# A change to a kernel

A Trainium2 kernel in raw Bass. Each change is traced through the code before it is run; then its result is given, and at the end why.

## The inputs

From the reference program:

~~~python
kernel_name = 'mk_gnn_ffn_d1_gnn_r8_481e9d'
~~~

The reference program's inputs, by name, type and shape:

~~~text
x: float32 [12500, 256]
src: int32 [200000]
dst: int32 [200000]
edge_weight: float32 [200000]
L0_gnn_W1: float32 [256, 256]
L0_gnn_b1: float32 [256]
L0_gnn_W2: float32 [256, 256]
L0_gnn_b2: float32 [256]
L0_ffn_W1: float32 [256, 1024]
L0_ffn_b1: float32 [1024]
L0_ffn_Wg: float32 [1024, 8]
L0_ffn_bg: float32 [8]
L0_ffn_Wd: float32 [8, 1024, 256]
L0_ffn_bd: float32 [8, 256]
~~~

## The kernel

This version passes the check below. Parts that the changes do not touch are left out, as marked.

~~~python
import concourse.bass as bass
from concourse import mybir
from contextlib import ExitStack
P = 128
def bass_gnn_then_routed_ffn(
    nc: bass.Bass,
    x: bass.AP,
    src: bass.AP,
    dst: bass.AP,
    edge_weight: bass.AP,
    gnn_W1: bass.AP,
    gnn_b1: bass.AP,
# ... lines 13 to 21 left out
):
    f32, i32, i16 = mybir.dt.float32, mybir.dt.int32, mybir.dt.int16
    ALU, ACT, AX = mybir.AluOpType, mybir.ActivationFunctionType, mybir.AxisListType
    N, C = x.shape
    E = dst.shape[0]
    HID = ffn_W1.shape[1]
    NX = ffn_Wg.shape[1]
    KC = C // P
    KH = HID // P
    T = 4
    GE = T * P
    W = 96
    SLOTS = 8
    HALF = SLOTS // 2
    ITERS = -(-E // (GE * SLOTS))
    NG = ITERS * SLOTS
    NH = NG // HALF
    NB = -(-N // P)
    LAST = N - (NB - 1) * P
    NPAD = NB * P
    LEAD = 3
    DEPTH = 5
    AGG = NPAD + W
    GCH = -(-NG // P)
    AHEAD = 4
    TBL = NG + AHEAD * HALF
    FULL_ROWS = E // GE
    LAST_EDGES = E - FULL_ROWS * GE
    BODY = (GCH - 1) * P
    TAILG = NG - BODY
    NT = NB + NX - 1
    QB = 4
    RING = 2 * QB
# ... lines 55 to 58 left out
    PG = P + NX
    PERB = 512 // PG
    FUSED = 2 * PERB
# ... lines 62 to 75 stand in the diff
    ctx = ExitStack()
    with ctx:
        def sb(name, shape, dt=f32):
            return ctx.enter_context(nc.sbuf_tensor(name, shape, dt))
        def ps(name, shape):
            return ctx.enter_context(nc.psum_tensor(name, shape, f32))
        def sem(name):
            return ctx.enter_context(nc.semaphore(name))
        aggT = sb("aggT", [P, KC, AGG])
        rows = sb("rows", [P, SLOTS, T, C])
        tdst = sb("tdst", [P, T, TBL])
        twgt = sb("twgt", [P, T, TBL])
        tsrc = sb("tsrc", [P, T, TBL], i16)
        idx = sb("idx", [P, AHEAD, HALF, T], i32)
        S = sb("S", [P, HALF, T, W])
        Sov = sb("Sov", [P, T, W])
# ... lines 92 to 98 left out
        identg = sb("identg", [P, KH, PG])
        b1col = sb("b1col", [P, KH])
        brow = sb("brow", [P, 2 * C + NX])
        zb = sb("zb", [P, C])
        ident = sb("ident", [P, P])
# ... lines 104 to 114 stand in the diff
        zexp = sb("zexp", [P, C])
        work = sb("work", [P, 16 * C])
        HT = work[:, 0:HID].rearrange("p (k n) -> p k n", k=KH)
        hid = work[:, HID:2 * HID].rearrange("p (k n) -> p k n", k=KH)
        payh = work[:, 2 * HID:3 * HID]
        w0 = 3 * HID
# ... lines 121 to 131 stand in the diff
        iota_w, tnum = iota_p[:, 0:W], iota_p[:, 0:NT]
        node = sb("node", [P, NB])
        lists = sb("lists", [P, 2, NT])
# ... lines 135 to 141 left out
        rdst_i, rsrc_i, rwgt, rdst, rsrc, rrel = table(0, i32), table(1, i32), table(2), table(3), table(4), table(5)
# ... lines 143 to 170 left out
        pB = ps("pB", [P, 1024])
        pC = ps("pC", [P, 1024])
        pOV = pZ[:, C:C + KC * W]
# ... lines 174 to 177 left out
        def group_sum(u):
            at = u % 2 * C
            return pA[:, u // 2, at:at + KC * W]
        block = ctx.enter_context(nc.Block())
        s_held = {e.engine: sem(f"held_{n}") for n, e in
                  (("sync", nc.sync), ("pool", nc.gpsimd), ("dve", nc.vector), ("act", nc.scalar))}
# ... lines 184 to 208 stand in the diff
        s_gath = [[sem(f"rows_gathered_{l}_{i}") for i in range(SLOTS)] for l in range(2)]
        s_S = [sem(f"S_ready_{l}") for l in range(2)]
        s_mm = [sem(f"group_multiplied_{l}") for l in range(2)]
        s_add = [sem(f"group_added_{l}") for l in range(2)]
        s_ovS = [sem(f"overflow_S_ready_{l}") for l in range(2)]
        s_ovmm = [sem(f"overflow_multiplied_{l}") for l in range(2)]
        s_ovadd = [sem(f"overflow_added_{l}") for l in range(2)]
# ... lines 216 to 224 left out
        s_h1st = sem("h1_stored")
# ... lines 226 to 234 left out
        s_hb = sem("hidden_biased")
        s_gelu = sem("hidden_activated")
# ... lines 237 to 264 left out
        def need(eng, semaphore, value):
            if isinstance(value, int) and value < 1:
                return
            eng.wait_ge(semaphore, value)
        def hold(eng, semaphore, value):
            if isinstance(value, int) and value < 1:
                return
            eng.wait_ge(semaphore, value)
            if not isinstance(value, int):
                eng.sem_inc(s_held[eng.engine], 1)
        class Steps:
            def __init__(self, eng, semaphore):
                self.eng, self.sem, self.base, self.n = eng, semaphore, 0, 0
            def then(self, ins, own=False):
                self.n += 1
                ins.then_inc(self.sem, 1)
                (hold if own else need)(self.eng, self.sem, self.base + self.n)
# ... lines 282 to 284 left out
        def runs(eng, count):
            yield 0
            with eng.Fori(1, count - 1) as i:
                yield i
            yield count - 1
# ... lines 290 to 293 left out
        def half_flags(eng, h):
            v = eng.value_load(regs[0:1, bass.ds(h, 1), 0], min_val=0, max_val=(1 << 17) - 1)
            return v >> 16, (v >> 8) & 255, v & 255
        def overflow_windows(eng, g):
            ws = eng.value_load(wins[0:1, bass.ds(g, 1), 0], min_val=0, max_val=NG * P)
            we = eng.value_load(wins[0:1, bass.ds(g, 1), 1], min_val=0, max_val=NG * P)
            return ws, we
        def ticks(eng, start, end, tick):
            with eng.If(start < end):
                with eng.Fori(start, end) as j:
                    tick(nc.s_assert_within(j, 0, NB - 1, skip_runtime_bounds_check_because=
# ... lines 305 to 346 stand in the diff
            for at, frm in ((0, gnn_b1), (C, gnn_b2), (2 * C, ffn_bg)):
                n = frm.shape[0]
                sp.dma_start(brow[:, at:at + n], frm.rearrange("(a n) -> a n", a=1).to_broadcast([P, n]))\
# ... lines 350 to 352 left out
            sp.sem_inc(s_free[0], 1)
# ... lines 354 to 398 left out
        def _(pool):
# ... lines 400 to 407 left out
            pool.affine_select(out=flip[:, :], in_=ones[:, :], compare_op=ALU.is_equal, fill=0.0, base=-(P - 1),
                               pattern=[[1, P]], channel_multiplier=1).then_inc(s_const, 1)
            pool.affine_select(out=upto[:, :], in_=zeros[:, 0, :], compare_op=ALU.is_gt, fill=-1.0, base=0,
                               pattern=[[1, P]], channel_multiplier=-1).then_inc(s_const, 1)
            for t in (tdst, twgt, tsrc):
                pool.memset(t[:, :, NG:TBL], 0.0).then_inc(s_tbl_clear, 1)
            for to, pattern, base, per_lane in ((woff, [[W, KWIN + 1]], 0, 0),
                                                (prefer, [[-1, NX]], NX, 0), (iota_p, [[1, P]], 0, 0),
# ... lines 416 to 449 stand in the diff
                hold(pool, s_ids, t + 1)
                pool.indirect_dma_start(payx[:, q, :], None, pay_d,
                                        bass.IndirectOffsetOnAxis(ids[:, r:r + 1], 0)).then_inc(s_pg[q], 16)
            def scatter(t, q, r):
                hold(pool, s_o, t + 3)
                pool.indirect_dma_start(out, bass.IndirectOffsetOnAxis(ids[:, r:r + 1], 0), obuf[:, q, :],
                                        None, bounds_check=N - 1, oob_is_err=False).then_inc(s_out[q], 16)
# ... lines 457 to 466 left out
        def _(act):
            def copy_table(n):
                c = n % GCH
# ... lines 470 to 502 stand in the diff
                hold(act, s_z[layer], j + 1)
                act.activation(stage[:, :, :], aggT[:, :, block_of(j)],
                               ACT.Copy).then_inc(s_stage[layer], 1)
            def exponent(layer, j):
                act.wait_ge(s_zb[layer], j + 2)
                act.wait_ge(s_elu[layer], j + 1)
                act.activation(zneg[:, :], zb[:, :], ACT.Relu, scale=-1.0).then_inc(s_zneg[layer], 1)
                act.wait_ge(s_zneg[layer], j + 1)
                act.activation(zexp[:, :], zneg[:, :], ACT.Exp, scale=-1.0).then_inc(s_zexp[layer], 1)
            def tick1(j, h):
                if flows(0, j):
                    stage_block(0, j, h)
                exponent(0, j)
                if flows(0, j):
                    hold(act, s_stage[0], j + 2)
                    act.activation(aggT[:, :, block_of(j)], zeros[:, :, :], ACT.Copy).then_inc(s_blkclear, 1)
            def tick2(j, h):
# ... lines 520 to 531 left out
                act.activation(payh[:, FUSED * P:], pT[:, C:C + (KH - FUSED) * P], ACT.Copy).then_inc(s_payc, 1)
                if flows(4, j):
                    act.wait_ge(s_hb, j + 2)
                    act.wait_ge(s_log, j + 2)
# ... lines 536 to 544 stand in the diff
                        ticks(act, start, end, lambda j: (tick1, tick2)[layer](j, h))
                _, start, end = half_flags(act, NH)
# ... lines 547 to 553 left out
            GATE, NUM = per_node(4), per_node(12)
# ... lines 555 to 564 left out
            def copy_half(t, b2):
                act.wait_ge(s_eT, t + 1)
                act.wait_ge(s_y, t + 1)
                act.activation(HTx[:, b2, 0:KH // 2, :],
                               (pB, pC)[b2][:, 0:512].rearrange("p (k n) -> p k n", k=KH // 2),
                               ACT.Copy).then_inc(s_eTa, 1)
# ... lines 571 to 574 left out
        @block.vector
        def _(dve):
# ... lines 577 to 600 stand in the diff
                tc.then(v.tensor_scalar(Qi, Di, 5, None, ALU.arith_shift_right))
                tc.then(v.tensor_copy(Q, Qi))
                tc.then(v.tensor_scalar(D, Q, 21846.0, None, ALU.mult))
# ... lines 604 to 653 stand in the diff
            tc.then(v.tensor_copy(NVf[:, 0:NG], pROW[1]))
            tc.then(v.tensor_scalar(HIr[:, 0:NG], NVf[:, 0:NG], float(W), float(W - 1), ALU.mult, ALU.add))
# ... lines 656 to 662 left out
            for r in range(2):
                pair = regs[0:1, 0:NH, 1 + r]
# ... lines 665 to 669 left out
            tc.then(v.tensor_reduce(A[:, 0:NH], HIr[:, 0:NG].rearrange("o (h g) -> o h g", g=HALF),
                                    axis=AX.X, op=ALU.max))
# ... lines 672 to 674 left out
                A, B, d = B, A, 2 * d
            tc.then(v.tensor_copy(R[:, 0:NH], A[:, 1:NH + 1]))
# ... lines 677 to 682 stand in the diff
            tc.then(v.tensor_tensor(FL, INC4[:, :, HALF - 1], STA4[:, :, 0], ALU.subtract))
            tc.then(v.tensor_scalar(FL, FL, 1.0, 65536.0, ALU.min, ALU.mult))
            tc.then(v.memset(FLX[:, NH:NH + 1], 0.0))
            tc.then(v.tensor_tensor(FLX[:, 1:NH + 1], FLX[:, 1:NH + 1], A[:, 0:NH], ALU.add))
# ... lines 687 to 693 stand in the diff
            for sm in (s_zb[0], s_zb[1], s_xn2, s_hb, s_elu[0], s_elu[1], s_var2, s_xTc, s_lg):
                dve.sem_inc(sm, 1)
            dve.sem_inc(s_o, 2)
            dve.wait_ge(s_const, NCONST)
            dve.wait_ge(s_tcopied, 3 * GCH)
            dve.wait_ge(s_tbl_clear, 3)
            dve.wait_ge(s_regs, 1)
            dve.wait_ge(s_aggclear, 2)
            def build_S(layer, g, half):
                dve.wait_ge(s_mm[layer], g + (SLOTS - HALF + 1))
                for t in range(T):
                    last = v.tensor_scalar(S[:, half, t, :], iota_w[:, :], tdst[:, t, bass.ds(g, 1)],
                                           twgt[:, t, bass.ds(g, 1)], ALU.is_equal, ALU.mult)
                last.then_inc(s_S[layer], 1)
# ... lines 708 to 725 left out
            def bases_of(h, u):
                pair = dve.value_load(regs[0:1, bass.ds(h, 1), 1 + u // 2], min_val=0,
                                      max_val=(1 << 2 * PACK) - 1)
                return [nc.s_assert_within(one, 0, N - 1, skip_runtime_bounds_check_because=
                                           "a dst is below the number of nodes")
                        for one in (pair & ((1 << PACK) - 1), pair >> PACK)]
            def wide_groups(layer, h):
                hold(dve, s_add[layer], HALF * h + HALF)
                for u in range(0, HALF, 2):
# ... lines 735 to 751 stand in the diff
                dve.wait_ge(s_elu[layer], j + 1)
                v.tensor_tensor(zb[:, :], pZ[:, 0:C], brow[:, layer * C:(layer + 1) * C], ALU.add)\
                 .then_inc(s_zb[layer], 1)
            def elu(layer, j, to):
                dve.wait_ge(s_zexp[layer], j + 2)
                v.tensor_scalar(zexp[:, :], zexp[:, :], -1.0, None, ALU.add).then_inc(s_eln[layer], 1)
# ... lines 758 to 762 left out
            def tick1(j):
                z_biased(0, j)
                elu(0, j, hout).then_inc(s_elu[0], 1)
# ... lines 766 to 775 left out
            def tick2(j):
# ... lines 777 to 796 left out
                if flows(1, j):
# ... lines 798 to 800 left out
                    v.tensor_tensor(x1, zb[:, :], xb, ALU.add).then_inc(s_elu[1], 1)
                    dve.wait_ge(s_elu[1], j + 2)
                    bc.then(v.bn_stats(bstat[:, :], x1), own=True)
                    v.bn_aggr(bmv[:, :], bstat[:, :]).then_inc(s_var2, 1)
            for layer in range(2):
                if layer:
                    dve.wait_ge(s_blkclear, NB)
                    dve.wait_ge(s_w, 8 * 16)
                    for s in range(SLOTS):
                        dve.wait_ge(s_gath[0][s], 16 * T * ITERS)
                    for at in range(AHEAD):
                        stage_idx(layer, at, at)
                    tc.then(v.memset(pC[:, :], 0.0))
# ... lines 814 to 827 stand in the diff
                if layer == 0:
                    tick1(NB)
# ... lines 830 to 833 left out
            dve.wait_ge(s_lg, NB + DEPTH + 2)
            dve.wait_ge(s_mm[1], NG + SLOTS)
            lg = LG[:, 0:NB, :]
            DL, EX, SC, OH, CNT, INC, PL = (gate(n) for n in range(7))
            MX, EM, SM, RS, GATE, SMX, VAL, AT, FARV, PLACE, TIL, LAN, NUM = (per_node(n) for n in range(13))
# ... lines 839 to 858 left out
            HB = NB // 2
# ... lines 860 to 939 left out
            dve.wait_ge(s_out[0], 16 * (NT // QB))
            output(NT - 1, 0)
        @block.tensor
        def _(pe):
            mm = nc.tensor.matmul
# ... lines 945 to 950 stand in the diff
                at = NG - c * P - cnt
                for to, vector in zip(pROW, (gvec(0), gvec(3))):
# ... lines 953 to 971 stand in the diff
            for sm in (s_xT, s_hT, s_z[0], s_z[1], s_log, s_hback):
                pe.sem_inc(sm, 1)
            pe.sem_inc(s_y, 2)
            def products(slot, Sx, to, semaphore):
                for k in range(KC):
                    for t in range(T):
                        last = mm(to[:, k * W:(k + 1) * W], rows[:, slot, t, k * P:(k + 1) * P], Sx[:, t, :],
                                  start=(t == 0), stop=(t == T - 1))
                last.then_inc(semaphore, 1)
# ... lines 981 to 987 left out
            def tick1(j):
                z_part(0, j)
            def tick2(j):
# ... lines 991 to 1007 left out
                if flows(3, j):
                    pe.wait_ge(s_hb, j + 2)
                    for m in range(KH):
                        for k in range(KC):
                            last = mm(pB[:, m * P:(m + 1) * P], w1[:, k, m * P:(m + 1) * P], xnT[:, k, :],
                                      start=(k == 0), stop=(k == KC - 1))
                    last.then_inc(s_hT, 1)
                if flows(0, j):
                    z_part(1, j)
                if flows(2, j):
                    pe.wait_ge(s_xn2, j + 2)
                    pe.wait_ge(s_payc, j + 2)
# ... lines 1020 to 1055 stand in the diff
            pe.wait_ge(s_payc, NB + DEPTH + 1)
            pe.wait_ge(s_hb, NB + 5)
            HB = NB // 2
            for to, what in ((pB, upto), (pC, ones)):
                for n in range(2):
                    last = mm(to[:, n * 512:n * 512 + HB * NX], what[:, :],
# ... lines 1062 to 1115 left out
~~~

## The check

Each version is built for the chip and then run in the instruction-level simulator with its race detector on. The run must end, and the outputs must be finite and agree with the reference within bounds. A version can fail by a data race, a semaphore race, a deadlock, NaN or inf, wrong values, a read of memory that it has not written, or a refusal by the build. The simulator fills memory that was never written with NaN and refuses most reads of bytes that still belong to an earlier tile.

## Change 1, to the kernel above

~~~diff
--- before.py
+++ after.py
@@ -62,14 +62,16 @@
     EPS = 1e-5
     PACK = 14
     KWIN = (N - 1) // W
-    LNC = NB // T
-    LNI = LNC // SLOTS
-    LNB = 4
-    LTAIL = NB - LNC * T
+    LNT = 7
+    LNR = LNT * P
+    LNC = NB // LNT
+    RAWI = LNC // 2
+    LNSHORT = LNC * LNR - N
     assert NH - 1 + LEAD >= NB
     assert SLOTS == 2 * HALF and HALF == 4 and NB < 256 and NPAD < (1 << PACK)
     assert NB % (2 * LB) == 0 and C + (KH - FUSED) * P <= 512 and 0 < TAILG <= 32 and FULL_ROWS > BODY
-    assert LNC == LNI * SLOTS and SLOTS % LNB == 0 and 3 * GCH <= LNC and LTAIL == 2 and NT % RING == 1 and NH < P
+    assert NB == LNC * LNT and LNC == 2 * RAWI and RAWI % 2 == 1 and LNC == 14 and NT % RING == 1 and NH < P
+    assert ITERS % 2 == 1 and ITERS > RAWI + 2
     xn_d = nc.dram_tensor("xn_scratch", [N, C], f32, kind="Internal").ap()
     h1_d = nc.dram_tensor("h1_scratch", [NPAD, C], f32, kind="Internal").ap()
     pay_d = nc.dram_tensor("pay_scratch", [NPAD, PAY], f32, kind="Internal").ap()
@@ -104,11 +106,6 @@
         flip = sb("flip", [P, P])
         ones = sb("ones", [P, P])
         upto = sb("upto", [P, P])
-        stats = sb("stats", [P, LNB, T, 6])
-        mv = sb("mv", [P, LNB, T, 2])
-        std = sb("std", [P, LNB, T])
-        rstd = sb("rstd", [P, LNB, T])
-        nmr = sb("nmr", [P, LNB, T])
         zeros = sb("zeros", [P, KC, P])
         stage = sb("stage", [P, KC, P])
         zneg = sb("zneg", [P, C])
@@ -121,11 +118,29 @@
         xnT = work[:, w0:w0 + C].rearrange("p (k n) -> p k n", k=KC)
         xn2, x1, xb = (work[:, w0 + C * n:w0 + C * (n + 1)] for n in (1, 2, 3))
         hout = payh[:, 0:C]
+        xc = [work[:, at:at + LNT * C].rearrange("p (t c) -> p t c", t=LNT) for at in (0, 2 * HID + C)]
+        assert LNT * C <= 2 * HID and 2 * HID + C + LNT * C <= 16 * C
         bstat = sb("bstat", [P, 6])
         bmv = sb("bmv", [P, 2])
         bstd = sb("bstd", [P, 2])
         lgpart = sb("lgpart", [P, 2, NX])
         LG = sb("LG", [P, NB + DEPTH + 1, NX])
+        lgflat = LG[:, :, :].rearrange("p b e -> p (b e)")
+        lg0 = 0
+        def of_logits(*shape):
+            nonlocal lg0
+            n = 1
+            for d in shape:
+                n *= d
+            lg0 += n
+            assert lg0 <= (NB + DEPTH + 1) * NX
+            return lgflat[:, lg0 - n:lg0]
+        stats = of_logits(SLOTS, T, 6).rearrange("p (s t k) -> p s t k", s=SLOTS, t=T)
+        mv = of_logits(SLOTS, T, 2).rearrange("p (s t k) -> p s t k", s=SLOTS, t=T)
+        std, rstd, nmr = (of_logits(SLOTS, T).rearrange("p (s t) -> p s t", s=SLOTS) for _ in range(3))
+        xstats = of_logits(LNT, 6).rearrange("p (t k) -> p t k", t=LNT)
+        xmv = of_logits(LNT, 2).rearrange("p (t k) -> p t k", t=LNT)
+        xstd, xrstd, xnmr = (of_logits(LNT) for _ in range(3))
         epsc = sb("epsc", [P, 1])
         prefer = sb("prefer", [P, NX])
         iota_p = sb("iota_p", [P, P])
@@ -184,25 +199,31 @@
         s_const = sem("constants_ready")
         NCONST = 10
         s_rows_clear = sem("edge_rows_padded")
-        s_rows = sem("edge_rows_loaded")
+        s_rows = [sem(f"edge_rows_loaded_{n}") for n in ("src", "dst", "weight")]
         s_w = sem("weights_loaded")
         s_tchain = sem("dve_table_step")
         s_float = sem("edge_rows_float")
+        s_rel = sem("edge_rows_relative")
         s_tT = sem("table_transposed")
         s_tcopied = sem("table_copied")
         s_gvec = sem("group_vectors_ready")
         s_grow = sem("group_rows_ready")
         s_regs = sem("register_table_ready")
         s_tbl_clear = sem("tables_cleared")
-        s_xin = [sem(f"x_loaded_{i}") for i in range(SLOTS)]
-        s_xst = [sem(f"xn_stored_{i}") for i in range(SLOTS)]
-        s_ln = sem("dve_layernorm_step")
-        s_var = sem("variance_ready")
-        s_std = sem("std_ready")
-        s_nmr = sem("layernorm_scales_ready")
-        s_nd = sem("normalised_by_dve")
-        s_na = sem("normalised_by_act")
-        s_np = sem("normalised_by_pool")
+        s_st = sem("row_statistics_taken")
+        s_var = sem("row_variance_ready")
+        s_std = sem("row_std_ready")
+        s_rstd = sem("row_rstd_ready")
+        s_nmr = sem("row_scales_ready")
+        s_na = sem("rows_normalised")
+        s_xin = sem("x_chunk_loaded")
+        s_xs = sem("x_chunk_statistics_taken")
+        s_xvar = sem("x_chunk_variance_ready")
+        s_xstd = sem("x_chunk_std_ready")
+        s_xrstd = sem("x_chunk_rstd_ready")
+        s_xnmr = sem("x_chunk_scales_ready")
+        s_xna = sem("x_chunk_normalised")
+        s_xst = sem("x_chunk_stored")
         s_aggclear = sem("aggT_cleared")
         s_blkclear = sem("aggT_block_cleared")
         s_idx = [sem(f"indices_staged_{l}") for l in range(2)]
@@ -305,42 +326,22 @@
                                             "the table's last end is the number of blocks"))
         @block.sync
         def _(sp):
-            def x_chunk(c):
-                return x[bass.ds(c * (T * P), T * P), :].rearrange("(p t) f -> p t f", t=T)
-            def xn_chunk(c):
-                return xn_d[bass.ds(c * (T * P), T * P), :].rearrange("(p t) f -> p t f", t=T)
-            XAHEAD = SLOTS - 2
-            for c in range(4):
-                sp.dma_start(rows[:, c, :, :], x_chunk(c)).then_inc(s_xin[c], 16)
+            tables = ((rsrc_i, src, s_rows[0]), (rdst_i, dst, s_rows[1]), (rwgt, edge_weight, s_rows[2]))
+            def body(to, frm, done):
+                sp.dma_start(to[:, 0:GCH - 1, :],
+                             frm[0:BODY * GE].rearrange("(c p e) -> p c e", p=P, e=GE)).then_inc(done, 16)
+            def tail(to, frm, done):
+                sp.dma_start(to[0:FULL_ROWS - BODY, GCH - 1, :],
+                             frm[BODY * GE:FULL_ROWS * GE].rearrange("(p e) -> p e", e=GE)).then_inc(done, 16)
+                sp.dma_start(to[FULL_ROWS - BODY:FULL_ROWS - BODY + 1, GCH - 1, 0:LAST_EDGES],
+                             frm[FULL_ROWS * GE:E].rearrange("(a e) -> a e", a=1)).then_inc(done, 16)
+            body(*tables[0])
+            body(*tables[1])
             sp.wait_ge(s_rows_clear, 3)
-            for to, frm in ((rdst_i, dst), (rsrc_i, src), (rwgt, edge_weight)):
-                sp.dma_start(to[:, 0:GCH - 1, :],
-                             frm[0:BODY * GE].rearrange("(c p e) -> p c e", p=P, e=GE)).then_inc(s_rows, 16)
-                sp.dma_start(to[0:FULL_ROWS - BODY, GCH - 1, :],
-                             frm[BODY * GE:FULL_ROWS * GE].rearrange("(p e) -> p e", e=GE)).then_inc(s_rows, 16)
-                sp.dma_start(to[FULL_ROWS - BODY:FULL_ROWS - BODY + 1, GCH - 1, 0:LAST_EDGES],
-                             frm[FULL_ROWS * GE:E].rearrange("(a e) -> a e", a=1)).then_inc(s_rows, 16)
-            for c in range(4, XAHEAD):
-                sp.dma_start(rows[:, c, :, :], x_chunk(c)).then_inc(s_xin[c], 16)
-            for i in runs(sp, LNI):
-                for s in range(SLOTS):
-                    c = SLOTS * i + s
-                    to = (s + XAHEAD) % SLOTS
-                    if not isinstance(i, int) or c + XAHEAD <= LNC:
-                        need(sp, s_xst[to], 16 * (i + 1 if s >= 2 else i))
-                        if isinstance(i, int) and c + XAHEAD == LNC:
-                            sp.dma_start(rows[:, to, 0, :], x[LNC * T * P:(NB - 1) * P, :]).then_inc(s_xin[to], 16)
-                            sp.dma_start(rows[0:LAST, to, 1, :], x[(NB - 1) * P:N, :]).then_inc(s_xin[to], 16)
-                        else:
-                            sp.dma_start(rows[:, to, :, :], x_chunk(c + XAHEAD)).then_inc(s_xin[to], 16)
-                    sp.wait_ge(s_nd, c + 1)
-                    sp.wait_ge(s_na, c + 1)
-                    sp.wait_ge(s_np, c + 1)
-                    sp.dma_start(xn_chunk(c), rows[:, s, :, :]).then_inc(s_xst[s], 16)
-            sp.wait_ge(s_nd, LNC + 1)
-            sp.wait_ge(s_na, LNC + 1)
-            sp.dma_start(xn_d[LNC * T * P:(NB - 1) * P, :], rows[:, 0, 0, :]).then_inc(s_xst[0], 16)
-            sp.dma_start(xn_d[(NB - 1) * P:N, :], rows[0:LAST, 0, 1, :]).then_inc(s_xst[0], 16)
+            tail(*tables[0])
+            tail(*tables[1])
+            body(*tables[2])
+            tail(*tables[2])
             for to, frm in ((wg1, gnn_W1), (wg2, gnn_W2), (w1, ffn_W1),
                             (identg[:, :, P:PG], ffn_Wg)):
                 sp.dma_start(to[:, :, :], frm.rearrange("(k p) n -> p k n", p=P)).then_inc(s_w, 16)
@@ -416,34 +417,36 @@
                                                 (node, [[P, NB]], 0, 1)):
                 pool.iota(to[:, :], pattern, base=base, channel_multiplier=per_lane,
                           allow_small_or_imprecise_dtypes=True).then_inc(s_const, 1)
-            for i in runs(pool, LNI):
-                for s in range(SLOTS):
-                    c = SLOTS * i + s
-                    hold(pool, s_nmr, c + 1)
-                    pool.tensor_scalar(rows[:, s, T - 1, :], rows[:, s, T - 1, :], mv[:, s % LNB, T - 1, 0:1],
-                                       rstd[:, s % LNB, T - 1:T], ALU.subtract, ALU.mult).then_inc(s_np, 1)
-            for layer, source in ((0, xn_d), (1, h1_d)):
-                if layer == 0:
-                    pool.wait_ge(s_xst[0], 16 * (LNI + 2))
-                    for s in range(1, SLOTS):
-                        pool.wait_ge(s_xst[s], 16 * LNI)
-                else:
-                    pool.wait_ge(s_h1st, 16 * NB)
-                def iteration(i, par):
-                    for s in range(SLOTS):
-                        g = SLOTS * i + s
-                        if s % HALF == 0:
-                            hold(pool, s_idx[layer], 2 * i + s // HALF + 1)
-                        hold(pool, s_mm[layer], g + 1)
-                        for t in range(T):
-                            at = idx[:, 2 * par + s // HALF, s % HALF, t:t + 1]
-                            pool.indirect_dma_start(rows[:, s, t, :], None, source,
-                                                    bass.IndirectOffsetOnAxis(at, 0))\
-                                .then_inc(s_gath[layer][s], 16)
-                with pool.Fori(0, ITERS // 2) as q:
-                    for par in range(2):
-                        iteration(2 * q + par, par)
-                iteration(ITERS - 1, (ITERS - 1) % 2)
+            def gathers(layer, source, i, par, half):
+                for u in range(HALF):
+                    s = half * HALF + u
+                    if u == 0:
+                        hold(pool, s_idx[layer], 2 * i + half + 1)
+                    hold(pool, s_mm[layer], SLOTS * i + s + 1)
+                    for t in range(T):
+                        at = idx[:, 2 * par + half, u, t:t + 1]
+                        pool.indirect_dma_start(rows[:, s, t, :], None, source,
+                                                bass.IndirectOffsetOnAxis(at, 0))\
+                            .then_inc(s_gath[layer][s], 16)
+            def iteration(layer, source, i, par):
+                for half in range(2):
+                    gathers(layer, source, i, par, half)
+            with pool.Fori(0, RAWI // 2) as q:
+                for par in range(2):
+                    iteration(0, x, 2 * q + par, par)
+            iteration(0, x, RAWI - 1, (RAWI - 1) % 2)
+            gathers(0, x, RAWI, RAWI % 2, 0)
+            pool.wait_ge(s_xst, 16 * LNC + 1)
+            gathers(0, xn_d, RAWI, RAWI % 2, 1)
+            with pool.Fori((RAWI + 1) // 2, ITERS // 2) as q:
+                for par in range(2):
+                    iteration(0, xn_d, 2 * q + par, par)
+            iteration(0, xn_d, ITERS - 1, (ITERS - 1) % 2)
+            pool.wait_ge(s_h1st, 16 * NB)
+            with pool.Fori(0, ITERS // 2) as q:
+                for par in range(2):
+                    iteration(1, h1_d, 2 * q + par, par)
+            iteration(1, h1_d, ITERS - 1, (ITERS - 1) % 2)
             pool.wait_ge(s_payst, 16 * NB)
             pool.wait_ge(s_x1st, 16 * NB)
             def gather(t, q, r):
@@ -470,33 +473,15 @@
                 cnt = P if c < GCH - 1 else TAILG
                 act.wait_ge(s_tT, n + 1)
                 at = NG - c * P - cnt
-                act.activation((tdst, tsrc, twgt)[n // GCH][:, :, at:at + cnt],
+                act.activation((tsrc, tdst, twgt)[n // GCH][:, :, at:at + cnt],
                                pB[:, (n % 2) * 512:(n % 2 + 1) * 512].rearrange("p (t g) -> p t g", t=T)[:, :, 0:cnt],
                                ACT.Copy).then_inc(s_tcopied, 1)
-            def root(c, par, n):
-                act.wait_ge(s_var, c + 1)
-                act.activation(std[:, par, 0:n], mv[:, par, 0:n, 1], ACT.Sqrt, bias=epsc[:, :]).then_inc(s_std, 1)
-            def normalise(c, slot, par, n):
-                act.wait_ge(s_nmr, c + 1)
-                for t in range(1, max(n - 1, 2)):
-                    last = act.activation(rows[:, slot, t, :], rows[:, slot, t, :], ACT.Identity,
-                                          bias=nmr[:, par, t:t + 1], scale=rstd[:, par, t:t + 1])
-                last.then_inc(s_na, 1)
-            for i in runs(act, LNI):
-                for s in range(SLOTS):
-                    c = SLOTS * i + s
-                    root(c, s % LNB, T)
-                    if isinstance(c, int) and c >= LNC - 3 * GCH:
-                        copy_table(c - (LNC - 3 * GCH))
-                    if not (isinstance(c, int) and c == 0):
-                        normalise(c - 1, (s - 1) % SLOTS, (s - 1) % LNB, T)
-            root(LNC, 0, LTAIL)
-            normalise(LNC - 1, SLOTS - 1, LNB - 1, T)
-            normalise(LNC, 0, 0, LTAIL)
-            act.wait_ge(s_tcopied, 3 * GCH)
+            for n in range(3 * GCH):
+                copy_table(n)
             act.wait_ge(s_const, NCONST)
             act.wait_ge(s_grow, 1)
-            act.activation(aggT[:, 1, :], zeros[:, 0, 0:1].to_broadcast([P, AGG]), ACT.Copy).then_inc(s_aggclear, 1)
+            act.wait_ge(s_tcopied, 3 * GCH)
+            act.activation(aggT[:, 0, :], zeros[:, 0, 0:1].to_broadcast([P, AGG]), ACT.Copy).then_inc(s_aggclear, 1)
             act.wait_ge(s_regs, 1)
             def stage_block(layer, j, h):
                 act.wait_ge(s_add[layer], HALF * h + HALF)
@@ -536,9 +521,59 @@
                     act.activation(HT, hid, ACT.Gelu).then_inc(s_gelu, 1)
             for sm in (s_stage[0], s_zexp[0], s_stage[1], s_zexp[1], s_std2, s_gelu, s_payc):
                 act.sem_inc(sm, 1)
+            def chunk_rows(c):
+                at = c * LNR - ((c + 3) >> 4) * LNSHORT - ((c + 2) >> 4) * LNR
+                return bass.ds(at if isinstance(c, int) else nc.s_assert_within(
+                    at, 0, N - LNR, skip_runtime_bounds_check_because="the last chunk ends at the last row"), LNR)
+            def load_chunk(c, buf):
+                act.dma_start(xc[buf], x[chunk_rows(c), :].rearrange("(p t) f -> p t f", t=LNT)).then_inc(s_xin, 16)
+            def row_root(pair, s):
+                act.wait_ge(s_var, pair + 1)
+                act.activation(std[:, s:s + 2, :], mv[:, s:s + 2, :, 1], ACT.Sqrt, bias=epsc[:, :]).then_inc(s_std, 1)
+            def row_normalise(pair, s):
+                act.wait_ge(s_nmr, pair + 1)
+                for n in range(2):
+                    for t in range(T):
+                        last = act.activation(rows[:, s + n, t, :], rows[:, s + n, t, :], ACT.Identity,
+                                              bias=nmr[:, s + n, t:t + 1], scale=rstd[:, s + n, t:t + 1])
+                    last.then_inc(s_na, 1)
+            def chunk_root(c):
+                act.wait_ge(s_xvar, c + 1)
+                act.activation(xstd[:, :], xmv[:, :, 1], ACT.Sqrt, bias=epsc[:, :]).then_inc(s_xstd, 1)
+            def chunk_normalise(c, buf):
+                act.wait_ge(s_xnmr, c + 1)
+                for t in range(LNT):
+                    last = act.activation(xc[buf][:, t, :], xc[buf][:, t, :], ACT.Identity,
+                                          bias=xnmr[:, t:t + 1], scale=xrstd[:, t:t + 1])
+                last.then_inc(s_xna, 1)
+            def chunk_store(c, buf):
+                hold(act, s_xna, c + 1)
+                hold(act, s_xst, 16 * c + 1)
+                act.dma_start(xn_d[chunk_rows(c), :].rearrange("(p t) f -> p t f", t=LNT), xc[buf])\
+                   .then_inc(s_xst, 16)
+            load_chunk(0, 0)
+            act.sem_inc(s_xst, 1)
+            for pair in range(HALF // 2):
+                row_root(pair, 2 * pair)
+            for pair in range(HALF // 2):
+                row_normalise(pair, 2 * pair)
+            with act.Fori(0, RAWI) as i:
+                for half in range(2):
+                    h = 2 * i + half
+                    _, start, end = half_flags(act, h)
+                    ticks(act, start, end, lambda j: tick1(j, h))
+                    ahead = (1 - half) * HALF
+                    row_root(2 * h + 2, ahead)
+                    row_normalise(2 * h + 2, ahead)
+                    chunk_root(h)
+                    row_root(2 * h + 3, ahead + 2)
+                    row_normalise(2 * h + 3, ahead + 2)
+                    chunk_normalise(h, half)
+                    chunk_store(h, half)
+                    load_chunk(h + 1, 1 - half)
             act.preload_act_table(ACT.Exp)
             for layer in range(2):
-                with act.Fori(0, ITERS) as i:
+                with act.Fori(0 if layer else RAWI, ITERS) as i:
                     for half in range(2):
                         h = 2 * i + half
                         _, start, end = half_flags(act, h)
@@ -577,24 +612,34 @@
             v = nc.vector
             tc = Steps(dve, s_tchain)
             tc.then(v.memset(epsc[:, :], EPS))
-            dve.wait_ge(s_const, 4)
-            v.tensor_copy(identg[:, :, 0:P], ident[:, :].unsqueeze(1).to_broadcast([P, KH, P])).then_inc(s_const, 1)
+            v.memset(aggT[:, 1, :], 0.0).then_inc(s_aggclear, 1)
+            def stage_idx(layer, h, at):
+                to = idx[:, bass.ds(at, 1), :, :].rearrange("p a g t -> p (a g) t")
+                v.tensor_copy(to, tsrc[:, :, bass.ds(h * HALF, HALF)].rearrange("p t g -> p g t"))\
+                 .then_inc(s_idx[layer], 1)
             def tables():
-                dve.wait_ge(s_rows, 9 * 16)
                 parts = ((P, slice(0, GCH - 1)), (TAILG, slice(GCH - 1, GCH)))
+                dve.wait_ge(s_rows[0], 3 * 16)
                 for n, c in parts:
                     v.tensor_copy(rsrc[0:n, c, :], rsrc_i[0:n, c, :]).then_inc(s_float, 1)
+                dve.wait_ge(s_rows[1], 3 * 16)
+                for n, c in parts:
                     tc.then(v.tensor_copy(rdst[0:n, c, :], rdst_i[0:n, c, :]))
                 LO, HI, D, Q = gvec(0), gvec(1), gvec(2), gvec(3)
                 Di, Qi, NVi = gvec(5, i32), gvec(6, i32), gvec(7, i32)
                 tc.then(v.memset(flat[:, 6 * RW:6 * RW + 2 * GCH], 0.0))
                 for n, c in parts:
-                    v.tensor_reduce(LO[0:n, c], rdst[0:n, c, :], axis=AX.X, op=ALU.min)
-                    tc.then(v.tensor_reduce(HI[0:n, c], rdst[0:n, c, :], axis=AX.X, op=ALU.max))
+                    tc.then(v.tensor_reduce(LO[0:n, c], rdst[0:n, c, :], axis=AX.X, op=ALU.min))
+                dve.wait_ge(s_tcopied, GCH)
+                dve.wait_ge(s_tbl_clear, 3)
+                for at in range(AHEAD):
+                    stage_idx(0, at, at)
                 for c in range(GCH):
                     n = P if c < GCH - 1 else TAILG
                     v.tensor_scalar(rrel[0:n, c, :], rdst[0:n, c, :], LO[0:n, c:c + 1], None, ALU.subtract)\
-                     .then_inc(s_float, 1)
+                     .then_inc(s_rel, 1)
+                for n, c in parts:
+                    tc.then(v.tensor_reduce(HI[0:n, c], rdst[0:n, c, :], axis=AX.X, op=ALU.max))
                 assert W == 96
                 tc.then(v.tensor_tensor(D, HI, LO, ALU.subtract))
                 tc.then(v.tensor_copy(Di, D))
@@ -604,50 +649,9 @@
                 tc.then(v.tensor_copy(Di, D))
                 tc.then(v.tensor_scalar(NVi, Di, 16, None, ALU.arith_shift_right))
                 v.tensor_copy(Q, NVi).then_inc(s_gvec, 1)
-            lnc = Steps(dve, s_ln)
-            def statistics(c, slot, par, n):
-                for t in range(n):
-                    last = v.bn_stats(stats[:, par, t, :], rows[:, slot, t, :])
-                lnc.then(last, own=True)
-                for t in range(n):
-                    last = v.bn_aggr(mv[:, par, t, :], stats[:, par, t, :])
-                last.then_inc(s_var, 1)
-            def scales(c, slot, par, n):
-                dve.wait_ge(s_std, c + 1)
-                lnc.then(v.reciprocal(rstd[:, par, 0:n], std[:, par, 0:n]))
-                v.scalar_tensor_tensor(out=nmr[:, par, 0:n], in0=mv[:, par, 0:n, 0], scalar=-1.0,
-                                       in1=rstd[:, par, 0:n], op0=ALU.mult, op1=ALU.mult).then_inc(s_nmr, 1)
-                v.tensor_scalar(rows[:, slot, 0, :], rows[:, slot, 0, :], mv[:, par, 0, 0:1], rstd[:, par, 0:1],
-                                ALU.subtract, ALU.mult).then_inc(s_nd, 1)
-            for i in runs(dve, LNI):
-                if isinstance(i, int) and i == 1:
-                    tables()
-                first_chunk = isinstance(i, int) and i == 0
-                lnc.base, lnc.n = 0 if first_chunk else 2 * SLOTS * i - 1, 0
-                for s in range(SLOTS):
-                    c = SLOTS * i + s
-                    dve.wait_ge(s_xin[s], 16 * (i + 1))
-                    need(dve, s_na, c - (LNB - 1))
-                    need(dve, s_np, c - (LNB - 1))
-                    statistics(c, s, s % LNB, T)
-                    if s or not first_chunk:
-                        scales(c - 1, (s - 1) % SLOTS, (s - 1) % LNB, T)
-            lnc.base, lnc.n = 2 * LNC - 1, 0
-            dve.wait_ge(s_xin[0], 16 * (LNI + 2))
-            dve.wait_ge(s_na, LNC - (LNB - 1))
-            dve.wait_ge(s_np, LNC - (LNB - 1))
-            statistics(LNC, 0, 0, LTAIL)
-            scales(LNC - 1, SLOTS - 1, LNB - 1, T)
-            scales(LNC, 0, 0, LTAIL)
-            def stage_idx(layer, h, at):
-                to = idx[:, bass.ds(at, 1), :, :].rearrange("p a g t -> p (a g) t")
-                v.tensor_copy(to, tsrc[:, :, bass.ds(h * HALF, HALF)].rearrange("p t g -> p g t"))\
-                 .then_inc(s_idx[layer], 1)
-            dve.wait_ge(s_tcopied, 3 * GCH)
-            for at in range(AHEAD):
-                stage_idx(0, at, at)
-            dve.wait_ge(s_grow, 1)
-            v.memset(aggT[:, 0, :], 0.0).then_inc(s_aggclear, 1)
+            tables()
+            dve.wait_ge(s_const, 4)
+            v.tensor_copy(identg[:, :, 0:P], ident[:, :].unsqueeze(1).to_broadcast([P, KH, P])).then_inc(s_const, 1)
             dve.wait_ge(s_grow, 1)
             LOr, HIr, NVf, INC, STA = grow(1, i32), grow(0), grow(2), grow(3), grow(4)
             tc.then(v.tensor_copy(LOr[:, 0:NG], pROW[0]))
@@ -677,6 +681,7 @@
             tc.then(v.tensor_scalar(R[:, 0:NH], R[:, 0:NH], 7, None, ALU.arith_shift_right))
             tc.then(v.tensor_copy(A[:, 0:NH], R[:, 0:NH]))
             tc.then(v.tensor_scalar(A[:, 0:NH], A[:, 0:NH], -1.0, float(NB - 1), ALU.mult, ALU.add))
+            dve.wait_ge(s_const, NCONST)
             tc.then(v.tensor_scalar(B[:, 0:NH], tnum[0:1, 0:NH], float(LEAD), None, ALU.add))
             tc.then(v.tensor_tensor(A[:, 0:NH], A[:, 0:NH], B[:, 0:NH], ALU.min))
             INC4, STA4 = (a[:, 0:NG].rearrange("o (h g) -> o h g", g=HALF) for a in (INC, STA))
@@ -687,7 +692,7 @@
             tc.then(v.scalar_tensor_tensor(out=FLX[:, 2:NH + 1], in0=A[:, 0:NH - 1], scalar=256.0,
                                            in1=FLX[:, 2:NH + 1], op0=ALU.mult, op1=ALU.add))
             tc.then(v.tensor_copy(regs[0:1, :, 0], FLX))
-            tc.then(v.memset(work[:, :], 0.0))
+            tc.then(v.memset(work[:, LNT * C:2 * HID + C], 0.0))
             tc.then(v.memset(pZ[:, :], 0.0))
             tc.then(v.memset(pT[:, 0:C], 0.0))
             v.memset(bmv[:, :], 1.0).then_inc(s_regs, 1)
@@ -735,17 +740,48 @@
                     bases = bases_of(h, u)
                     for n in range(2):
                         overflow(layer, HALF * h + u + n, bases[n])
-            def edges_half(layer, h):
-                for u in range(0, HALF, 2):
-                    g = HALF * h + u
-                    bases = bases_of(h, u)
-                    dve.wait_ge(s_mm[layer], g + 2 + SLOTS)
-                    for n in range(2):
-                        hold(dve, s_add[layer], g + n + HALF)
-                        to = aggT[:, :, bass.ds(bases[n], W)]
-                        v.tensor_tensor(to, to, group_sum(u + n).rearrange("p (k n) -> p k n", k=KC), ALU.add)\
-                         .then_inc(s_add[layer], 1)
-                        build_S(layer, g + n + HALF, u + n)
+            def edges_pair(layer, h, u):
+                g = HALF * h + u
+                bases = bases_of(h, u)
+                dve.wait_ge(s_mm[layer], g + 2 + SLOTS)
+                for n in range(2):
+                    hold(dve, s_add[layer], g + n + HALF)
+                    to = aggT[:, :, bass.ds(bases[n], W)]
+                    v.tensor_tensor(to, to, group_sum(u + n).rearrange("p (k n) -> p k n", k=KC), ALU.add)\
+                     .then_inc(s_add[layer], 1)
+                    build_S(layer, g + n + HALF, u + n)
+            def row_statistics(pair, s, value):
+                for n in range(2):
+                    dve.wait_ge(s_gath[0][s + n], value)
+                    for t in range(T):
+                        last = v.bn_stats(stats[:, s + n, t, :], rows[:, s + n, t, :])
+                last.then_inc(s_st, 1)
+                hold(dve, s_st, pair + 1)
+                for n in range(2):
+                    for t in range(T):
+                        last = v.bn_aggr(mv[:, s + n, t, :], stats[:, s + n, t, :])
+                last.then_inc(s_var, 1)
+            def row_scales(pair, s):
+                dve.wait_ge(s_std, pair + 1)
+                v.reciprocal(rstd[:, s:s + 2, :], std[:, s:s + 2, :]).then_inc(s_rstd, 1)
+                dve.wait_ge(s_rstd, pair + 1)
+                v.scalar_tensor_tensor(out=nmr[:, s:s + 2, :], in0=mv[:, s:s + 2, :, 0], scalar=-1.0,
+                                       in1=rstd[:, s:s + 2, :], op0=ALU.mult, op1=ALU.mult).then_inc(s_nmr, 1)
+            def chunk_statistics(c, buf):
+                dve.wait_ge(s_xin, 16 * (c + 1))
+                for t in range(LNT):
+                    last = v.bn_stats(xstats[:, t, :], xc[buf][:, t, :])
+                last.then_inc(s_xs, 1)
+                hold(dve, s_xs, c + 1)
+                for t in range(LNT):
+                    last = v.bn_aggr(xmv[:, t, :], xstats[:, t, :])
+                last.then_inc(s_xvar, 1)
+            def chunk_scales(c):
+                dve.wait_ge(s_xstd, c + 1)
+                v.reciprocal(xrstd[:, :], xstd[:, :]).then_inc(s_xrstd, 1)
+                dve.wait_ge(s_xrstd, c + 1)
+                v.scalar_tensor_tensor(out=xnmr[:, :], in0=xmv[:, :, 0], scalar=-1.0, in1=xrstd[:, :],
+                                       op0=ALU.mult, op1=ALU.mult).then_inc(s_xnmr, 1)
             def z_biased(layer, j):
                 dve.wait_ge(s_z[layer], j + 1)
                 dve.wait_ge(s_zexp[layer], j + 1)
@@ -814,14 +850,37 @@
                 dve.sem_inc(s_add[layer], HALF)
                 for u in range(HALF):
                     build_S(layer, u, u)
-                with dve.Fori(0, ITERS) as i:
+                if layer == 0:
+                    for pair in range(HALF // 2):
+                        row_statistics(pair, 2 * pair, 16 * T)
+                    for pair in range(HALF // 2):
+                        row_scales(pair, 2 * pair)
+                    with dve.Fori(0, RAWI) as i:
+                        for half in range(2):
+                            h = 2 * i + half
+                            ahead, value = (1 - half) * HALF, (i + half + 1) * (16 * T)
+                            ovf, start, end = half_flags(dve, h)
+                            with dve.If(ovf > 0):
+                                wide_groups(0, h)
+                            row_statistics(2 * h + 2, ahead, value)
+                            ticks(dve, start, end, tick1)
+                            edges_pair(0, h, 0)
+                            row_scales(2 * h + 2, ahead)
+                            chunk_statistics(h, half)
+                            row_statistics(2 * h + 3, ahead + 2, value)
+                            edges_pair(0, h, 2)
+                            chunk_scales(h)
+                            row_scales(2 * h + 3, ahead + 2)
+                            stage_idx(0, h + AHEAD, (i & 1) * 2 + half)
+                with dve.Fori(0 if layer else RAWI, ITERS) as i:
                     for half in range(2):
                         h = 2 * i + half
                         ovf, start, end = half_flags(dve, h)
                         with dve.If(ovf > 0):
                             wide_groups(layer, h)
                         ticks(dve, start, end, (tick1, tick2)[layer])
-                        edges_half(layer, h)
+                        for u in range(0, HALF, 2):
+                            edges_pair(layer, h, u)
                         stage_idx(layer, h + AHEAD, (i & 1) * 2 + half)
                 _, start, end = half_flags(dve, NH)
                 ticks(dve, start, end, (tick1, tick2)[layer])
@@ -945,6 +1004,20 @@
             for layer in range(2):
                 pe.sem_inc(s_mm[layer], SLOTS)
             pe.wait_ge(s_const, 4)
+            def transposed(n, rowtable, c):
+                cnt = P if c < GCH - 1 else TAILG
+                need(pe, s_tcopied, n - 1)
+                for t in range(T):
+                    at = (n % 2) * 512 + t * P
+                    last = mm(pB[:, at:at + cnt], rowtable[0:cnt, c, t * P:(t + 1) * P],
+                              flip[0:cnt, P - cnt:P], start=True, stop=True)
+                last.then_inc(s_tT, 1)
+            pe.wait_ge(s_float, 2)
+            for c in range(GCH):
+                transposed(c, rsrc, c)
+            for c in range(GCH):
+                pe.wait_ge(s_rel, c + 1)
+                transposed(GCH + c, rrel, c)
             pe.wait_ge(s_gvec, 1)
             for c in range(GCH):
                 cnt = P if c < GCH - 1 else TAILG
@@ -953,19 +1026,9 @@
                     last = mm(to[:, at:at + cnt], vector[0:cnt, c:c + 1], flip[0:cnt, P - cnt:P],
                               start=True, stop=True)
             last.then_inc(s_grow, 1)
-            pe.wait_ge(s_float, 2 + GCH)
-            pe.wait_ge(s_rows, 9 * 16)
-            n = 0
-            for rowtable in (rrel, rsrc, rwgt):
-                for c in range(GCH):
-                    cnt = P if c < GCH - 1 else TAILG
-                    need(pe, s_tcopied, n - 1)
-                    for t in range(T):
-                        at = (n % 2) * 512 + t * P
-                        last = mm(pB[:, at:at + cnt], rowtable[0:cnt, c, t * P:(t + 1) * P],
-                                  flip[0:cnt, P - cnt:P], start=True, stop=True)
-                    last.then_inc(s_tT, 1)
-                    n += 1
+            pe.wait_ge(s_rows[2], 3 * 16)
+            for c in range(GCH):
+                transposed(2 * GCH + c, rwgt, c)
             pe.wait_ge(s_tcopied, 3 * GCH)
             pe.wait_ge(s_regs, 1)
             pe.wait_ge(s_const, NCONST)
@@ -1020,36 +1083,42 @@
                     for k in range(KC):
                         last = nc.tensor.transpose(pT[:, k * P:(k + 1) * P], xn2[:, k * P:(k + 1) * P], ident[:, :])
                     last.then_inc(s_xT, 1)
-            def wide_groups(layer, i, h, half):
+            def rows_ready(layer, i, h, u, half, raw):
+                if raw:
+                    pe.wait_ge(s_na, HALF * h + u + 1)
+                else:
+                    pe.wait_ge(s_gath[layer][half * HALF + u], 16 * T * (i + 1))
+            def half_of(layer, i, half, raw, tick):
+                h = 2 * i + half
+                ovf, start, end = half_flags(pe, h)
+                with pe.If(ovf > 0):
+                    for u in range(HALF):
+                        ws, we = overflow_windows(pe, HALF * h + u)
+                        with pe.If(ws < we):
+                            with pe.Fori(ws, we) as w:
+                                rows_ready(layer, i, h, u, half, raw)
+                                pe.wait_ge(s_ovS[layer], w + 1)
+                                products(half * HALF + u, Sov, pOV, s_ovmm[layer])
+                            pe.wait_ge(s_ovadd[layer], we)
                 for u in range(HALF):
-                    s = half * HALF + u
-                    ws, we = overflow_windows(pe, HALF * h + u)
-                    with pe.If(ws < we):
-                        with pe.Fori(ws, we) as w:
-                            pe.wait_ge(s_gath[layer][s], 16 * T * (i + 1))
-                            pe.wait_ge(s_ovS[layer], w + 1)
-                            products(s, Sov, pOV, s_ovmm[layer])
-                        pe.wait_ge(s_ovadd[layer], we)
-            def edges_half(layer, i, h, half):
-                for u in range(HALF):
-                    s, g = half * HALF + u, HALF * h + u
-                    pe.wait_ge(s_gath[layer][s], 16 * T * (i + 1))
+                    g = HALF * h + u
+                    rows_ready(layer, i, h, u, half, raw)
                     pe.wait_ge(s_S[layer], g + 1)
                     if u % 2 == 0:
                         pe.wait_ge(s_add[layer], g + 2)
-                    products(s, S[:, u, :, :], group_sum(u), s_mm[layer])
+                    products(half * HALF + u, S[:, u, :, :], group_sum(u), s_mm[layer])
+                ticks(pe, start, end, tick)
             pe.wait_ge(s_w, 8 * 16)
-            for layer in range(2):
-                with pe.Fori(0, ITERS) as i:
+            with pe.Fori(0, RAWI) as i:
+                for half in range(2):
+                    half_of(0, i, half, True, tick1)
+            pe.wait_ge(s_na, HALF * (LNC + 1))
+            for layer, tick in ((0, tick1), (1, tick2)):
+                with pe.Fori(0 if layer else RAWI, ITERS) as i:
                     for half in range(2):
-                        h = 2 * i + half
-                        ovf, start, end = half_flags(pe, h)
-                        with pe.If(ovf > 0):
-                            wide_groups(layer, i, h, half)
-                        edges_half(layer, i, h, half)
-                        ticks(pe, start, end, (tick1, tick2)[layer])
+                        half_of(layer, i, half, False, tick)
                 _, start, end = half_flags(pe, NH)
-                ticks(pe, start, end, (tick1, tick2)[layer])
+                ticks(pe, start, end, tick)
             for j in range(NB, NB + DEPTH):
                 tick2(j)
             pe.wait_ge(s_oh, 1)
~~~

### Trace

1. Hunks in diff order.
 - Constants: `LNT`, `LNR`, `LNC`, `RAWI`, `LNSHORT`; new asserts.
 - SBUF: the layernorm tiles go. `xc` is two views of `work`; `stats`, `mv`, `std` and the `x...` statistics are views of `LG`.
 - Semaphores: `s_rows` becomes three; `s_rel`, `s_st`, `s_xin`, `s_xst`, `s_xna` and others become single.
 - SP: the x loads and stores go; the edge tables load in a new order.
 - Pool: the normalise step goes. Layer 0 gathers from `x` through iteration `RAWI` half 0, then from `xn_d`.
 - ACT: table copies come first; `aggT[:, 0]` is cleared; a raw loop normalises gathered rows and chunks and issues DMAs.
 - DVE: `aggT[:, 1]` is cleared first; tables are reordered; `work` is cleared in part; a raw loop is added.
 - PE: transposes are reordered; the new `half_of` has a raw form waiting on `s_na`.

2. Shapes. `zeros` is `[P, KC, P]`, and ACT and DVE clear `aggT[:, 0]` and `aggT[:, 1]`, so KC = 2 and C = 256. `assert NB == LNC * LNT` with `LNC == 14` gives NB = 98 and RAWI = 7. `LNT * C <= 2 * HID` gives HID >= 896, and `2 * HID + C + LNT * C <= 16 * C` gives HID <= 1024, so HID = 1024. Then `xc[0]` is `work` columns 0 to 1792 and `xc[1]` is 2304 to 4096. `HT` is 0 to 1024, `hid` 1024 to 2048, `hout` 2048 to 2304. The memset covers 1792 to 2304, so it misses both chunks, and `hout` is apart from them.

3. Edge tables. Does each wait count only its own DMAs? Each of `s_rows[0..2]` gets one body and two tails, 48, and every wait is for `3 * 16`. The two early bodies precede `s_rows_clear`. They write chunks 0 to GCH-2; whether the pad writes touch those chunks is in lines left out.

4. Transposes. PE waits `s_float` 2 for `rsrc`, `s_rel` c+1 for `rrel`, and `s_rows[2]` 48 for `rwgt`. ACT's `(tsrc, tdst, twgt)[n // GCH]` has the same order. `stage_idx(0, ...)` comes after `s_tcopied` >= GCH, which is all of `tsrc`, and after the pad clear by `s_tbl_clear`. ACT clears `aggT[:, 0]` after its copies and `s_grow`; where the tables live is left out.

5. Gathered rows. Do pair numbers, slots and gather counts agree?
 - Before the loop, pairs 0 and 1 use slots 0 to 3 with value 64.
 - h = 0: ahead 4, value 64, pairs 2 and 3, slots 4 to 7, iteration 0.
 - h = 1: ahead 0, value 128, pairs 4 and 5, iteration 1.
 - h = 7 (i = 3, half 1): ahead 0, value 320, iteration 4.
 - h = 13: ahead 0, value 512, pairs 28 and 29, iteration 7.

 Pool gathers from `x` in iterations 0 to 6 and iteration 7 half 0, the same 15 halves. `s_na` reaches 60, and `HALF * (LNC + 1)` is 60. Counts agree.

6. Can the raw loop hang? At half h, DVE's `row_statistics(2h+2)` needs gathers into the slots of half h-1, whose products are finished through `s_mm` by DVE's previous `edges_pair`. PE's products for h need `s_na` up to 4h+4 from the previous half, `s_S` built one half ahead, and `s_add` through group 4h-1. PE then ticks, freeing DVE's tick. ACT's order root, normalise, `chunk_root`, root, normalise, `chunk_normalise` meets DVE's `row_scales`, `chunk_statistics`, second `row_statistics`, `chunk_scales` and second `row_scales` without a cycle. Pool blocks at `s_xst` only after the last raw gathers are issued. No deadlock appears.

7. Chunk addresses. c = 12 starts at 12·LNR. c = 13: 16 >> 4 = 1, so 13·LNR − LNSHORT = N − LNR. c = 14: 17 >> 4 = 1 and 16 >> 4 = 1, giving N − LNR again, in bounds. Chunks 12 and 13 overlap in `xn_d`, yet `hold(act, s_xst, 16 * c + 1)` completes store 12 before store 13 is issued.

8. Chunk buffers. `load_chunk(h + 1, 1 - half)` refills the buffer of chunk h-1. `chunk_store(h)` has already held for `16 * h + 1`, with one seed, so stores 0 to h-1 are complete. Statistics wait `16 * (c + 1)` with no later load in flight. The statistics views are safe too: DVE overwrites them only after `s_std` or `s_xstd`, raised by ACT instructions queued behind the old readers, and the Trainium skill's PSUM page gives ScalarE a strict FIFO.

9. Last trip: i = 6, half = 1, h = 13. `load_chunk(14, 0)` is issued: a DMA write of `work` columns 0 to 1792, raising `s_xin` from 224 to 240. Who waits for 240? The only printed wait is `dve.wait_ge(s_xin, 16 * (c + 1))`, with c at most 13, so 224. In untouched lines `s_xin` was a list, so an old indexed use could not survive there unchanged. The load's completion is awaited by nobody.

10. Could another wait cover it? Pool's `s_xst` 225 covers stores, and the load is issued after store 13. DVE's layer 1 entry waits `s_blkclear`, `s_w`, `s_gath[0]`, all from other work. ACT proceeds to `preload_act_table` and later ticks; issuing a DMA is not its completion. The Trainium skill's DMA page says the ordering available is the completion semaphore, and placing work on the same queue is no substitute.

11. Does anything touch those bytes later? In layer 1, `act.activation(HT, hid, ACT.Gelu)` reads columns 1024 to 2048 and writes 0 to 1024. The write to `HT` overlaps the load, and the read of `hid` overlaps columns 1024 to 1792. Both follow the load only in ACT's issue order. The writer of `hid` is in left-out lines, but the printed Gelu suffices: a DMA write and an engine access to the same SBUF with no edge between them. Correcting any thought that only program distance matters, most of layer 0 lies between, so values would probably be right; a detector that follows ordering still sees an unordered pair.

12. Remaining places. `LG` views are dead before tick2, since chunk use is closed through `s_xna`, `s_xst` and the gathers, and row use through `s_na`. `xc[1]` is closed by store 13 before layer 1 uses `xnT`, `xn2` and `payh`. `idx` reuse is closed by DVE's earlier `s_gath` waits.

13. Forecast. The surplus load of chunk 14 into `xc[0]`, unordered with layer 1's use of `HT` and `hid`, is the one fault found. It exists on every schedule, and should be reported as a data race when the first such access comes. The residual doubt is whether the detector keeps a long-finished DMA open; otherwise results should be correct.

Verdict before the run: it fails with a data race (chance of passing: 30 in 100).

### Result

The version failed with a data race.

~~~text
RaceCondition: Single-core race (core 0)
WRITE(work) without proper synchronization with prior op WRITE(work) that updates x_chunk_loaded to 240, but this WRITE only waited on x_chunk_loaded >= 224. The prior op is SDMA packets on HWDGE queue of Activation (qActDynamicHW) engines 0,1,2,3,4,5,6,7,8,9,10,11,12,13,14,15 (#28 on engine 0).
Prior Instruction I-2137 : ACT DMACopy out=[dt.float32@work_set:[[4096, 128], [1, 1792]], R64[Activation_bcreg0_lo:Activation_bcreg0_hi]] in=[dt.float32@in_x_dram_set:R[Activation_tmp_2135][[1792, 128], [1, 1792]], R64[Activation_bcreg0_lo:Activation_bcreg0_hi]] queue=qActDynamicHW mode=Copy oob_is_err=True cce_op=AluOpType.bypass single_packet=False ant_dge_precooked=True  update:S[x_chunk_loaded]+=16
Current Instruction I-7262 : DVE TensorTensor wait:S[hidden_activated]>=R[DVE_tmp_7235] out=[dt.float32@work_set+1024:[[4096, 128], [1, 1024]]] in=[dt.float32@pB_set:[[1024, 128], [1, 1024]], dt.float32@b1col_set:[[8, 128], [1, 8], [0, 128]]] op=AluOpType.add  update:S[hidden_biased]++1
~~~

## Trying a fix

Steps 9 to 11 found this: x_chunk_loaded 240 is `load_chunk(14, 0)`, while DVE waited only for 224 before writing `hid`, `work` columns 1024 to 2048. One DVE wait for the fifteenth load before layer 1's `build_S` also orders PE and ACT.

~~~diff
--- before.py
+++ after.py
@@ -842,4 +842,5 @@
                 if layer:
                     dve.wait_ge(s_blkclear, NB)
+                    dve.wait_ge(s_xin, 16 * (LNC + 1))
                     dve.wait_ge(s_w, 8 * 16)
                     for s in range(SLOTS):
~~~

Fifteen loads raise `s_xin` by 16 each, so the wait for 240 is reachable and leaves none of them open. ACT issues load 14 without needing layer 1, so no cycle arises. PE gets the order through `s_S[1]`, ACT through `s_add[1]` and `s_hb`. The remaining doubt is a hidden second fault, likely around left-out accesses to `xb` or other columns of `work` that the chunks now share. Chance of passing: 80 in 100.

The patched version passed the check.

The run confirms that one DVE wait for 240 clears the reported race and that no second fault shows in the check; the patched version was not run on a chip. The patch cures the fault. DVE's layer 1 entry now waits for a load that nothing uses, so that overlap is given up. Skipping `load_chunk` at h = 13 should also remove the race; that was not run. The doubt about `xb` rested on left-out lines.

## Why change 1 failed

The rule comes from the message and from the Trainium skill's DMA page: a DMA's completion semaphore is the order available, not its issue.

Before the change the x chunks were loaded into `rows`, not `work`, the guard `c + XAHEAD <= LNC` stopped the prefetch at the last chunk, and DVE waited for every load.

On the chip too, issuing the load does not make it complete before later work. Yet the rest of layer 0 lies between, so a late load corrupting `hid` seems improbable; this was not run.

The trace in hindsight. Steps 9 to 11 decided it and hold: the load of chunk 14 is awaited by nobody and overlaps `hid`.

Step 11 named ACT's Gelu; the message reports the DVE write of `hid`, which the step left as unprinted. The bytes and cause are the same.

Step 12 is false in "`idx` reuse is closed by DVE's earlier `s_gath` waits". That holds for raw halves and h = 14, and for the staging at layer 1 entry; from h = 15 on in layer 0, and in every half of layer 1, `dve.wait_ge(s_mm[layer], g + 2 + SLOTS)` covers it, through PE's `s_gath` wait.

Step 2's HID = 1024 was not forced by its bounds (896 fits); the message's 1024 columns confirm it. The result settles step 13's doubt: the detector keeps the old DMA open. Step 1 is loose in saying that `s_rel`, `s_st` and `s_xna` "become single": they are new, and of the semaphores it names there only `s_xin` and `s_xst` were lists before. Steps 3 and 4 left unprinted lines open; the patched version passed with those lines as they are.

To carry over. To carry over: when a loop prefetches one chunk ahead, count the loads against the highest value waited for; a surplus last load into a buffer that is used again must either be left out or have its completion ordered before every later use of its buffer.
